# A change to a kernel

A Trainium2 kernel in raw Bass. Each change is traced through the code before it is run; then its result is given, and at the end why.

## The inputs

From the reference program:

~~~python
kernel_name = 'mk_prb_d1_jaxref_r4_92fa31'
~~~

The reference program's inputs, by name, type and shape:

~~~text
L0_attn_x: float32 [2, 1024, 512]
L0_attn_Wq: float32 [512, 512]
L0_attn_Wk: float32 [512, 512]
L0_attn_Wv: float32 [512, 512]
L0_attn_Wo: float32 [512, 512]
L0_ffn_router_weight: float32 [8, 512]
L0_ffn_e_score_correction_bias: float32 [8]
L0_ffn_gate_w: float32 [8, 352, 512]
L0_ffn_up_w: float32 [8, 352, 512]
L0_ffn_down_w: float32 [8, 512, 352]
L0_ffn_shared_gate_w: float32 [704, 512]
L0_ffn_shared_up_w: float32 [704, 512]
L0_ffn_shared_down_w: float32 [512, 704]
~~~

## The kernel

This version passes the check below. Parts that the changes do not touch are left out, as marked.

~~~python
import concourse.bass as bass
from concourse import mybir
from contextlib import ExitStack
# ... lines 4 to 9 stand in the diff
B, S, D = 2, 1024, 512
T = B * S
H, DK = 16, 32
P = 128
NT = T // P
KC = D // P
TBW = 512
# ... lines 17 to 23 stand in the diff
SCALE = DK ** -0.5
MASKED = -1e30
# ... lines 26 to 34 stand in the diff
            turn, at = divmod(c - lag, unroll)
            if isinstance(i, int):
                if 0 <= unroll * (i + turn) + at < count:
                    stage(i + turn, at)
            else:
                stage(i + turn, at)
    for i in range(min(first, last)):
        for c in range(unroll):
            step(i, c)
    if last > first:
# ... lines 45 to 68 stand in the diff
    def psum(name, shape):
        return ctx.enter_context(nc.psum_tensor(name, shape, F32))
# ... lines 71 to 77 stand in the diff
        x_tile = sbuf("x_tile", [P, U, D])
        stats = sbuf("stats", [P, U, 6])
        moments = sbuf("moments", [P, U, 2])
        var_eps = sbuf("var_eps", [P, U])
# ... lines 82 to 87 stand in the diff
        wv_hi = sbuf("wv_hi", [P, KC, D], F32R)
        wv_lo = sbuf("wv_lo", [P, KC, D], F32R)
        v_stage = sbuf("v_stage", [P, U, H, 2 * DK], F32R)
        ps_t = [psum(f"ps_t{n}", [P, KC, P]) for n in range(U)]
        ps_v = [psum(f"ps_v{n}", [P, D]) for n in range(U)]
        x_loaded = [sem(f"x_loaded{n}") for n in range(U)]
# ... lines 94 to 105 left out
        xn_ready = sem("xn_ready")
# ... lines 107 to 109 left out
        v_done = sem("v_done")
# ... lines 111 to 116 stand in the diff
                sp.dma_start(wv_raw[:, :, :], wv).then_inc(wv_loaded, 16)
                def load(i, c):
                    t = U * i + c
                    wait(sp, xn_ready, t - U + 1)
                    sp.dma_start(x_tile[:, c, :], x[bass.ds(t * P, P), :]).then_inc(x_loaded[c], 16)
                def save(i, c):
                    t = U * i + c
# ... lines 124 to 136 stand in the diff
            def _(pool):
                nc.gpsimd.memset(ident[:, :], 0.0).then_inc(ident_zeroed, 1)
                pool.wait_ge(ident_zeroed, 1)
                nc.gpsimd.affine_select(out=ident[:, :], in_=ident[:, :], compare_op=ALU.not_equal,
                                        fill=1.0, base=0, pattern=[[-1, P]],
                                        channel_multiplier=1).then_inc(ident_ready, 1)
            @block.vector
            def _(dve):
                def normalize(i, c):
# ... lines 146 to 152 left out
                    nc.vector.tensor_scalar(var_eps[:, c:c + 1], moments[:, c, 1:2], EPS, None,
                                            ALU.add).then_inc(var_ready, 1)
                def scale(i, c):
                    t = U * i + c
                    wait(dve, std_ready, t + 1)
# ... lines 158 to 163 stand in the diff
                def lo(i, c):
# ... lines 165 to 168 left out
                def v_lo(i, c):
                    t = U * i + c
                    wait(dve, v_hi_ready, t + 1)
                    v = v_stage[:, c]
# ... lines 173 to 178 stand in the diff
                pipeline(dve, NT, U, [(0, normalize), (0, scale), (1, lo), (2, v_lo)])
            @block.scalar
            def _(act):
# ... lines 182 to 203 left out
            def _(pe):
                pe.wait_ge(ident_ready, 1)
                def transpose(i, c):
                    t = U * i + c
                    wait(pe, xn_ready, t + 1)
                    wait(pe, lo_ready, t - U + 1)
                    for k in range(KC):
                        last = nc.tensor.transpose(ps_t[c][:, k, :], xn[:, c, k * P:(k + 1) * P],
                                                   ident[:, :])
                    last.then_inc(transposed, 1)
                def multiply(i, c):
# ... lines 215 to 223 left out
                    last.then_inc(v_done, 1)
                def first_multiply(i, c):
                    if isinstance(i, int) and i == 0 and c == 0:
# ... lines 227 to 233 stand in the diff
        CH = 2 * D // P
# ... lines 235 to 237 left out
        stage_hi = sbuf("stage_hi", [P, U, T], F32R)
        stage_lo = sbuf("stage_lo", [P, U, T], F32R)
# ... lines 240 to 244 left out
        score = sbuf("score", [P, NT, E])
        biased = sbuf("biased", [P, NT, E])
        G = E // 2
        group = sbuf("group", [P, NT, G])
        beats = sbuf("beats", [P, NT, E])
# ... lines 250 to 258 stand in the diff
        bias_loaded = sem("bias_loaded")
# ... lines 260 to 267 left out
        q_done = sem("q_done")
# ... lines 269 to 274 stand in the diff
                sp.dma_start(r_raw[:, :, :], router).then_inc(r_loaded, 16)
                sp.dma_start(bias_b[:, 0, :], bias.rearrange("(a e) -> a e", a=1).broadcast_to([P, E])).then_inc(bias_loaded, 16)
                def load(i, c):
                    t = U * i + c
                    wait(sp, w_lo_ready, t - U + 1)
                    sp.dma_start(w_raw[:, c], wqk[bass.ds(t, 1)].rearrange("a p k m -> (a p) k m")
                                 ).then_inc(w_loaded[c], 16)
# ... lines 282 to 289 stand in the diff
            @block.scalar
            def _(act):
                act.wait_ge(r_loaded, 16)
                nc.scalar.activation(r_hi[:, :, :], r_raw[:, :, :], ACT.Copy).then_inc(r_hi_ready, 1)
# ... lines 294 to 313 left out
            def _(pe):
# ... lines 315 to 330 left out
                def multiply(i, c):
                    t = U * i + c
                    wait(pe, w_lo_ready, t + 1)
                    for n in range(NTB):
                        wait(pe, q_lo_ready, NTB * (t - 1) + n + 1)
                        j = 0
                        for k in range(KC):
                            for a, b in ((w_hi, xt_hi), (w_lo, xt_hi), (w_hi, xt_lo)):
                                last = nc.tensor.matmul(ps_q[n][:, :], a[:, c, k, :],
                                                        b[:, k, n * TBW:(n + 1) * TBW],
                                                        start=(j == 0), stop=(j == 3 * KC - 1))
# ... lines 342 to 347 stand in the diff
                nc.vector.tensor_tensor(r_lo[:, :, :], r_raw[:, :, :], r_hi[:, :, :].bitcast(F32),
# ... lines 349 to 364 left out
                def then(instruction):
                    steps[0] += 1
                    instruction.then_inc(routing, 1)
# ... lines 368 to 373 stand in the diff
                        if e:
# ... lines 375 to 394 left out
                for j in range(2):
# ... lines 396 to 412 stand in the diff
    STEPS = B * H * NB
    QT = S // P
    ROWS = 3 * DK
    VW = 2 * DK + 2
# ... lines 417 to 425 left out
        first = max(0, (kt - 4 * qb) * P)
# ... lines 427 to 429 left out
    with ExitStack() as ctx:
        sbuf, psum, sem = allocator(nc, ctx)
# ... lines 432 to 451 left out
        head_loaded = [sem(f"head_loaded{n}") for n in range(HS)]
        row_saved = [sem(f"row_saved{n}") for n in range(HS)]
# ... lines 454 to 459 stand in the diff
# ... lines 460 to 475 left out
        with nc.Block() as block:
            @block.sync
            def _(sp):
                def load_head(i, c):
# ... lines 480 to 488 left out
# ... lines 489 to 494 stand in the diff
                    sp.dma_start(row_dram[bass.ds(g, 1), :].rearrange("a (t q) -> (a t) q", t=QT),
                                 row_stage[:, c, :].bitcast(F32)).then_inc(row_saved[c], 16)
# ... lines 497 to 503 stand in the diff
                nc.gpsimd.memset(eye[:, :], 0.0).then_inc(consts_zeroed, 1)
                pool.wait_ge(consts_zeroed, 2)
# ... lines 506 to 612 left out
            def _(pe):
# ... lines 614 to 670 left out
                def turn_o(i, c):
# ... lines 672 to 681 left out
                    last.then_inc(o_turned, 1)
# ... lines 683 to 703 stand in the diff
# ... lines 704 to 706 left out
        y_done = sem("a_y_done")
        added = sem("a_added")
        with nc.Block() as block:
# ... lines 710 to 720 stand in the diff
                nc.scalar.activation(wo_hi[:, :, :], wo_raw[:, :, :], ACT.Copy).then_inc(wo_hi_ready, 1)
                def hi(i, c):
                    t = U * i + c
                    wait(act, turned, t + 1)
                    wait(act, y_done, t - U + 1)
                    nc.scalar.activation(a_hi[:, c], ps_t[c][:, :, :], ACT.Copy).then_inc(hi_ready, 1)
                pipeline(act, NT, U, [(0, hi)])
            @block.vector
            def _(dve):
# ... lines 730 to 736 stand in the diff
                    wait(dve, hi_ready, t + 1)
                    nc.vector.tensor_tensor(a_lo[:, c], ps_t[c][:, :, :], a_hi[:, c].bitcast(F32),
                                            ALU.subtract).then_inc(lo_ready, 1)
                def add(i, c):
# ... lines 741 to 751 stand in the diff
# ... lines 752 to 759 left out
                def multiply(i, c):
# ... lines 761 to 769 left out
# ... lines 770 to 780 stand in the diff
        g_hi = sbuf("g_hi", [P, U, KC, F], F32R)
# ... lines 782 to 786 left out
        silu = sbuf("silu", [P, 2, TBW])
        hid = sbuf("hid", [P, 1, TBW])
        hid_hi = sbuf("hid_hi", [P, NF, TBW], F32R)
        hid_lo = sbuf("hid_lo", [P, NF, TBW], F32R)
        ps_g = [psum(f"ps_g{n}", [P, TBW]) for n in range(2)]
        ps_u = [psum(f"ps_u{n}", [P, TBW]) for n in range(2)]
        ps_y = [psum(f"ps_y{n}", [P, D]) for n in range(4)]
# ... lines 794 to 798 left out
        silu_ready = sem("silu_ready")
        hid_ready = sem("hid_ready")
        hid_hi_ready = sem("hid_hi_ready")
        hid_lo_ready = sem("hid_lo_ready")
# ... lines 803 to 808 stand in the diff
            @block.sync
            def _(sp):
                def load(i, c):
                    e = U * i + c
                    wait(sp, w_lo_ready, 4 * e)
                    for raw, src in ((g_raw, gate), (u_raw, up)):
                        sp.dma_start(raw[:, :, :], src[bass.ds(e, 1)].rearrange("a p k f -> (a p) k f")
                                     ).then_inc(loaded, 16)
                    rows = down[bass.ds(e, 1)].rearrange("a f d -> (a f) d")
# ... lines 818 to 828 stand in the diff
# ... lines 829 to 831 left out
            def _(act):
# ... lines 833 to 838 left out
                def chunks(i, c, tb):
                    e = U * i + c
                    for k, (f0, w) in enumerate(FCH):
# ... lines 842 to 846 left out
                        wait(act, hid_ready, n + 1)
                        wait(act, y_done, 4 * (NTB * e + tb))
                        nc.scalar.activation(hid_hi[0:w, k, :], hid[0:w, 0, :], ACT.Copy).then_inc(hid_hi_ready, 1)
# ... lines 850 to 856 stand in the diff
# ... lines 857 to 860 left out
                def add(e, i, c, tb):
# ... lines 862 to 871 stand in the diff
                        for k, (f0, w) in enumerate(FCH):
# ... lines 873 to 877 left out
                            nc.vector.tensor_tensor(hid[0:w, 0, :], ps_u[s][0:w, :], silu[0:w, s, :],
                                                    ALU.mult).then_inc(hid_ready, 1)
                            wait(dve, hid_hi_ready, n + 1)
                            nc.vector.tensor_tensor(hid_lo[0:w, k, :], hid[0:w, 0, :],
# ... lines 882 to 888 stand in the diff
                    e = U * i + c
                    wait(pe, w_lo_ready, 4 * (e + 1))
                    for tb in range(NTB):
# ... lines 892 to 907 left out
                        for q in range(4):
# ... lines 909 to 911 left out
                            for k, (f0, w) in enumerate(FCH):
                                for a, b in ((hid_hi, d_hi), (hid_hi, d_lo), (hid_lo, d_hi)):
                                    last = nc.tensor.matmul(ps_y[q][:, :], a[0:w, k, q * P:(q + 1) * P],
                                                            b[0:w, c, k, :], start=(j == 0),
# ... lines 916 to 922 stand in the diff
    import numpy as np
    import concourse.bacc as bacc
    from concourse.bass_utils import run_bass_kernel_spmd
    def by_partition(w):
# ... lines 927 to 935 stand in the diff
        d=L0_ffn_down_w, sg=L0_ffn_shared_gate_w, su=L0_ffn_shared_up_w,
        sd=L0_ffn_shared_down_w).items()}
    arrays = {
        "x": a["x"].reshape(T, D),
        "wqk": np.concatenate([columns(a["wq"].T), columns(a["wk"].T)]),
        "wv": by_partition(a["wv"].T),
# ... lines 942 to 956 stand in the diff
~~~

## The check

Each version is built for the chip and then run in the instruction-level simulator with its race detector on. The run must end, and the outputs must be finite and agree with the reference within bounds. A version can fail by a data race, a semaphore race, a deadlock, NaN or inf, wrong values, a read of memory that it has not written, or a refusal by the build. The simulator fills memory that was never written with NaN and refuses most reads of bytes that still belong to an earlier tile.

## Change 1, to the kernel above

~~~diff
--- before.py
+++ after.py
@@ -4,6 +4,7 @@
 F32 = mybir.dt.float32
 F32R = mybir.dt.float32r
 BF16 = mybir.dt.bfloat16
+I32 = mybir.dt.int32
 ALU = mybir.AluOpType
 ACT = mybir.ActivationFunctionType
 AX = mybir.AxisListType
@@ -17,7 +18,8 @@
 NTB = T // TBW
 E, F = 8, 352
 NSH = 2
-NBLK = E + NSH
+NST = (2 * T + E * (P - 1)) // P
+NSLOT = NST * P
 FCH = [(0, 128), (128, 128), (256, 96)]
 EPS = 1e-5
 ROUTE_SCALE = 2.5
@@ -26,9 +28,9 @@
 def wait(eng, sem, value):
     if not (isinstance(value, int) and value <= 0):
         eng.wait_ge(sem, value)
-def pipeline(eng, count, unroll, stages):
+def pipeline(eng, count, unroll, stages, back=0):
     deepest = max(lag for lag, _ in stages)
-    first = max(1, -(-deepest // unroll))
+    first = max(1, -(-(deepest + back) // unroll))
     last = count // unroll
     def step(i, c):
         for lag, stage in stages:
@@ -45,24 +47,36 @@
         with eng.Fori(first, last) as i:
             for c in range(unroll):
                 step(i, c)
-    for c in range(deepest):
+    for c in range(count - unroll * last + deepest):
         step(last + c // unroll, c % unroll)
-def moe_attention_kernel(nc, x, wqk, wv, wo, router, bias, gate, up, down, out):
-    q_hi = nc.dram_tensor("qk_hi", [2 * D, T], F32, kind="Internal").ap()
-    q_lo = nc.dram_tensor("qk_lo", [2 * D, T], F32, kind="Internal").ap()
+def moe_attention_kernel(nc, x, wqk, wv, wo, router, bias, gate, up, down, sgate, sup, sdown, out):
+    qk_hi = nc.dram_tensor("qk_hi", [2 * D, T], F32, kind="Internal").ap()
+    qk_lo = nc.dram_tensor("qk_lo", [2 * D, T], F32, kind="Internal").ap()
     v_dram = nc.dram_tensor("v_heads", [H, P, NT, 2 * DK], F32, kind="Internal").ap()
     row_dram = nc.dram_tensor("max_rows", [2 * H, S], F32, kind="Internal").ap()
+    xn_dram = nc.dram_tensor("xn_rows", [T + P, D], F32, kind="Internal").ap()
+    slots_dram = nc.dram_tensor("slots", [NSLOT, 2], F32, kind="Internal").ap()
     with ExitStack() as ctx:
-        xt_hi = ctx.enter_context(nc.sbuf_tensor("xt_hi", [P, KC, T], F32R))
-        xt_lo = ctx.enter_context(nc.sbuf_tensor("xt_lo", [P, KC, T], F32R))
         ident = ctx.enter_context(nc.sbuf_tensor("ident", [P, P], F32))
-        cw = ctx.enter_context(nc.sbuf_tensor("cw", [P, NT, NBLK], F32))
-        norm_phase(nc, x, wv, xt_hi, xt_lo, ident, v_dram)
-        project_phase(nc, wqk, router, bias, xt_hi, xt_lo, ident, cw, q_hi, q_lo)
-        acc = ctx.enter_context(nc.sbuf_tensor("acc", [P, NT, D], F32))
-        attend_phase(nc, ident, q_hi, q_lo, v_dram, row_dram, acc)
-        out_phase(nc, x, wo, ident, acc)
-        ffn_phase(nc, gate, up, down, xt_hi, xt_lo, cw, acc, out)
+        slot_of = ctx.enter_context(nc.sbuf_tensor("slot_of", [P, NT, 2], I32))
+        entry = ctx.enter_context(nc.sbuf_tensor("entry", [P, NT, 2, 2], F32))
+        slot_table = ctx.enter_context(nc.sbuf_tensor("slot_table", [P, NST, 2], F32))
+        expert_of = ctx.enter_context(nc.sbuf_tensor("expert_of", [P, NST], I32))
+        with nc.sbuf_tensor("xt_hi", [P, KC, T], F32R) as xt_hi, \
+                nc.sbuf_tensor("xt_lo", [P, KC, T], F32R) as xt_lo:
+            norm_phase(nc, x, wv, xt_hi, xt_lo, ident, v_dram, xn_dram, out)
+            project_phase(nc, wqk, router, bias, xt_hi, xt_lo, ident, slot_of, entry, slot_table,
+                          expert_of, qk_hi, qk_lo)
+            shared_phase(nc, x, sgate, sup, sdown, xt_hi, xt_lo, slot_of, entry, slot_table,
+                         slots_dram, out)
+        g_sb = ctx.enter_context(nc.sbuf_tensor("g_sb", [P, E * KC, F], F32))
+        u_sb = ctx.enter_context(nc.sbuf_tensor("u_sb", [P, E * KC, F], F32))
+        with nc.sbuf_tensor("attended", [P, NT, D], F32) as attended:
+            attend_phase(nc, ident, qk_hi, qk_lo, v_dram, row_dram, gate, up, g_sb, u_sb, attended)
+            with nc.sbuf_tensor("d_sb", [P, E * len(FCH), D], F32) as d_sb:
+                out_phase(nc, wo, down, ident, attended, d_sb, out)
+                routed_phase(nc, ident, g_sb, u_sb, d_sb, slot_table, expert_of, xn_dram, attended,
+                             out)
 def allocator(nc, ctx):
     def sbuf(name, shape, dt=F32):
         return ctx.enter_context(nc.sbuf_tensor(name, shape, dt))
@@ -71,7 +85,7 @@
     def sem(name):
         return ctx.enter_context(nc.semaphore(name))
     return sbuf, psum, sem
-def norm_phase(nc, x, wv, xt_hi, xt_lo, ident, v_dram):
+def norm_phase(nc, x, wv, xt_hi, xt_lo, ident, v_dram, xn_dram, out):
     with ExitStack() as ctx:
         sbuf, psum, sem = allocator(nc, ctx)
         U = 2
@@ -82,6 +96,7 @@
         std = sbuf("std", [P, U])
         rstd = sbuf("rstd", [P, U])
         xn = sbuf("xn", [P, U, D])
+        zeros = sbuf("zeros", [P, D])
         tile_hi = sbuf("tile_hi", [P, U, KC, P], F32R)
         tile_lo = sbuf("tile_lo", [P, U, KC, P], F32R)
         wv_raw = sbuf("wv_raw", [P, KC, D])
@@ -111,6 +126,9 @@
         v_hi_ready = sem("v_hi_ready")
         v_lo_ready = sem("v_lo_ready")
         passed = sem("passed")
+        xn_stored = [sem(f"xn_stored{n}") for n in range(U)]
+        zeros_ready = sem("zeros_ready")
+        zeros_stored = sem("zeros_stored")
         with nc.Block() as block:
             @block.sync
             def _(sp):
@@ -124,13 +142,22 @@
                     wait(sp, lo_ready, t + 1)
                     sp.dma_start(xt_hi[:, :, bass.ds(t * P, P)].bitcast(F32), tile_hi[:, c].bitcast(F32)).then_inc(xt_saved[c], 16)
                     sp.dma_start(xt_lo[:, :, bass.ds(t * P, P)].bitcast(F32), tile_lo[:, c].bitcast(F32)).then_inc(xt_saved[c], 16)
+                def store_xn(i, c):
+                    t = U * i + c
+                    wait(sp, xn_ready, t + 1)
+                    sp.dma_start(xn_dram[bass.ds(t * P, P), :], xn[:, c, :]).then_inc(xn_stored[c], 16)
                 def store_v(i, c):
                     t = U * i + c
                     wait(sp, v_lo_ready, t + 1)
                     sp.dma_start(v_dram[:, :, bass.ds(t, 1), :].rearrange("h p t d -> p h (t d)"),
                                  v_stage[:, c].bitcast(F32)).then_inc(v_stored[c], 16)
-                pipeline(sp, NT, U, [(0, load), (2, save), (3, store_v)])
+                sp.wait_ge(zeros_ready, 1)
+                sp.dma_start(xn_dram[T:, :], zeros[:, :]).then_inc(zeros_stored, 16)
+                sp.dma_start(out[T:, :], zeros[:, :]).then_inc(zeros_stored, 16)
+                pipeline(sp, NT, U, [(0, load), (1, store_xn), (2, save), (3, store_v)])
+                sp.wait_ge(zeros_stored, 32)
                 for n in range(U):
+                    sp.wait_ge(xn_stored[n], 16 * (NT // U))
                     sp.wait_ge(v_stored[n], 16 * (NT // U))
                     sp.wait_ge(xt_saved[n], 32 * (NT // U))
             @block.gpsimd
@@ -158,6 +185,7 @@
                     nc.vector.reciprocal(rstd[:, c:c + 1], std[:, c:c + 1]).then_inc(rstd_ready, 1)
                     wait(dve, rstd_ready, t + 1)
                     wait(dve, transposed, t - U + 1)
+                    wait(dve, xn_stored[c], 16 * i)
                     nc.vector.tensor_scalar(xn[:, c, :], x_tile[:, c, :], moments[:, c, 0:1],
                                             rstd[:, c:c + 1], ALU.subtract,
                                             ALU.mult).then_inc(xn_ready, 1)
@@ -173,6 +201,7 @@
                     nc.vector.tensor_tensor(v[:, :, DK:], ps_v[c][:, :].rearrange("p (h d) -> p h d", h=H),
                                             v[:, :, 0:DK].bitcast(F32),
                                             ALU.subtract).then_inc(v_lo_ready, 1)
+                nc.vector.memset(zeros[:, :], 0.0).then_inc(zeros_ready, 1)
                 dve.wait_ge(wv_hi_ready, 1)
                 nc.vector.tensor_tensor(wv_lo[:, :, :], wv_raw[:, :, :], wv_hi[:, :, :].bitcast(F32),
                                         ALU.subtract).then_inc(wv_lo_ready, 1)
@@ -227,7 +256,8 @@
                         pe.wait_ge(wv_lo_ready, 1)
                     multiply(i, c)
                 pipeline(pe, NT, U, [(0, transpose), (1, first_multiply)])
-def project_phase(nc, wqk, router, bias, xt_hi, xt_lo, ident, cw, q_hi, q_lo):
+def project_phase(nc, wqk, router, bias, xt_hi, xt_lo, ident, slot_of, entry, slot_table,
+                  expert_of, qk_hi, qk_lo):
     with ExitStack() as ctx:
         sbuf, psum, sem = allocator(nc, ctx)
         U = 2
@@ -250,9 +280,26 @@
         rank = sbuf("rank", [P, NT, E])
         chosen = sbuf("chosen", [P, NT, E])
         total = sbuf("total", [P, NT])
+        weight = sbuf("weight", [P, NT, E])
+        earlier = sbuf("earlier", [P, P])
+        ones = sbuf("ones", [P, P])
+        tile_no = sbuf("tile_no", [P, NST, 1])
+        pads = sbuf("pads", [P, 1], I32)
+        tokens = sbuf("tokens", [P, NT], I32)
+        tile_int = sbuf("tile_int", [P, NST], I32)
+        n_tiles = sbuf("n_tiles", [P, 1, E])
+        first_tile = sbuf("first_tile", [P, 1, E])
+        over = sbuf("over", [P, E, NT])
+        started = sbuf("started", [P, NST, E])
+        expert_f = sbuf("expert_f", [P, NST])
+        slot = sbuf("slot", [P, NT, E])
+        slot_a = sbuf("slot_a", [P, NT])
+        slot_b = sbuf("slot_b", [P, NT])
         ps_q = [psum(f"ps_q{n}", [P, TBW]) for n in range(NTB)]
         ps_r = psum("ps_r", [P, TBW])
         ps_s = psum("ps_s", [P, NT, E])
+        ps_rank = psum("ps_rank", [P, NT, E])
+        ps_count = psum("ps_count", [P, 1, E])
         w_loaded = [sem(f"w_loaded{n}") for n in range(U)]
         stored = [sem(f"stored{n}") for n in range(U)]
         r_loaded = sem("r_loaded")
@@ -269,6 +316,10 @@
         q_hi_ready = sem("q_hi_ready")
         q_lo_ready = sem("q_lo_ready")
         routing = sem("routing")
+        consts_zeroed = sem("r_consts_zeroed")
+        consts_ready = sem("r_consts_ready")
+        chosen_ready = sem("chosen_ready")
+        ranks_done = sem("ranks_done")
         with nc.Block() as block:
             @block.sync
             def _(sp):
@@ -282,8 +333,8 @@
                 def store(i, c):
                     t = U * i + c
                     wait(sp, q_lo_ready, NTB * (t + 1))
-                    sp.dma_start(q_hi[bass.ds(t * P, P), :], stage_hi[:, c].bitcast(F32)).then_inc(stored[c], 16)
-                    sp.dma_start(q_lo[bass.ds(t * P, P), :], stage_lo[:, c].bitcast(F32)).then_inc(stored[c], 16)
+                    sp.dma_start(qk_hi[bass.ds(t * P, P), :], stage_hi[:, c].bitcast(F32)).then_inc(stored[c], 16)
+                    sp.dma_start(qk_lo[bass.ds(t * P, P), :], stage_lo[:, c].bitcast(F32)).then_inc(stored[c], 16)
                 pipeline(sp, CH, U, [(0, load), (2, store)])
                 for n in range(U):
                     sp.wait_ge(stored[n], 32 * (CH // U))
@@ -342,6 +393,34 @@
                                 j += 1
                         last.then_inc(q_done, 1)
                 pipeline(pe, CH, U, [(0, multiply)])
+                pe.wait_ge(chosen_ready, 1)
+                pe.wait_ge(consts_ready, 5)
+                nc.tensor.matmul(ps_rank[:, :, :], earlier[:, :], chosen[:, :, :], start=True,
+                                 stop=False)
+                for t in range(NT - 1):
+                    later = NT - 1 - t
+                    nc.tensor.matmul(ps_rank[:, t + 1:, :], ones[:, :],
+                                     chosen[:, t:t + 1, :].broadcast_to([P, later, E]),
+                                     start=False, stop=(t == NT - 2))
+                for t in range(NT):
+                    last = nc.tensor.matmul(ps_count[:, :, :], ones[:, :], chosen[:, t:t + 1, :],
+                                            start=(t == 0), stop=(t == NT - 1))
+                last.then_inc(ranks_done, 1)
+            @block.gpsimd
+            def _(pool):
+                nc.gpsimd.memset(ones[:, :], 1.0).then_inc(consts_zeroed, 1)
+                pool.wait_ge(consts_zeroed, 1)
+                nc.gpsimd.affine_select(out=earlier[:, :], in_=ones[:, :], compare_op=ALU.is_gt,
+                                        fill=0.0, base=0, pattern=[[1, P]],
+                                        channel_multiplier=-1).then_inc(consts_ready, 1)
+                nc.gpsimd.iota(tokens[:, :], pattern=[[P, NT]], base=0,
+                               channel_multiplier=1).then_inc(consts_ready, 1)
+                nc.gpsimd.iota(tile_int[:, :], pattern=[[1, NST]], base=0,
+                               channel_multiplier=0).then_inc(consts_ready, 1)
+                nc.gpsimd.iota(pads[:, :], pattern=[[0, 1]], base=T,
+                               channel_multiplier=1).then_inc(consts_ready, 1)
+                pool.wait_ge(consts_ready, 4)
+                nc.gpsimd.tensor_copy(tile_no[:, :, 0], tile_int[:, :]).then_inc(consts_ready, 1)
             @block.vector
             def _(dve):
                 dve.wait_ge(r_hi_ready, 1)
@@ -368,6 +447,8 @@
                     dve.wait_ge(routing, steps[0])
                 def each(ap, n):
                     return ap.broadcast_to([P, NT, n])
+                def column(ap):
+                    return ap[:, :].rearrange("p (t a) -> p t a", a=1)
                 def top2(value, n, flag):
                     for e in range(n):
                         other = value[:, :, e:e + 1]
@@ -396,17 +477,58 @@
                     then(nc.vector.tensor_tensor(pairs[:, :, :, j], pairs[:, :, :, j],
                                                  group[:, :, :], ALU.mult))
                 top2(biased, E, chosen[:, :, :])
-                then(nc.vector.tensor_tensor(chosen[:, :, :], chosen[:, :, :], score[:, :, :],
+                dve.sem_inc(chosen_ready, 1)
+                then(nc.vector.tensor_tensor(weight[:, :, :], chosen[:, :, :], score[:, :, :],
                                              ALU.mult))
-                then(nc.vector.reduce_sum(total[:, :], chosen[:, :, :], AX.X))
+                then(nc.vector.reduce_sum(total[:, :], weight[:, :, :], AX.X))
                 then(nc.vector.tensor_scalar(total[:, :], total[:, :], 1e-20, None, ALU.add))
                 then(nc.vector.reciprocal(total[:, :], total[:, :]))
                 then(nc.vector.tensor_scalar(total[:, :], total[:, :], ROUTE_SCALE, None, ALU.mult))
-                then(nc.vector.tensor_tensor(cw[:, :, 0:E], chosen[:, :, :],
-                                             total[:, :].rearrange("p (t a) -> p t a", a=1)
-                                             .broadcast_to([P, NT, E]), ALU.mult))
-                then(nc.vector.memset(cw[:, :, E:], 1.0))
-def attend_phase(nc, ident, q_hi, q_lo, v_dram, row_dram, attended):
+                then(nc.vector.tensor_tensor(weight[:, :, :], weight[:, :, :], each(column(total), E),
+                                             ALU.mult))
+                dve.wait_ge(ranks_done, 1)
+                dve.wait_ge(consts_ready, 5)
+                then(nc.vector.tensor_scalar(total[:, :], tile_no[:, 0:NT, 0], float(P), None,
+                                             ALU.mult))
+                then(nc.vector.tensor_tensor(
+                    over[:, :, :], ps_count[:, :, :].rearrange("p a e -> p e a")
+                    .broadcast_to([P, E, NT]),
+                    total[:, :].rearrange("p (a t) -> p a t", a=1).broadcast_to([P, E, NT]),
+                    ALU.is_gt))
+                then(nc.vector.reduce_sum(n_tiles[:, 0, :], over[:, :, :], AX.X))
+                then(nc.vector.memset(first_tile[:, :, 0:1], 0.0))
+                for e in range(1, E):
+                    then(nc.vector.tensor_tensor(first_tile[:, :, e:e + 1], first_tile[:, :, e - 1:e],
+                                                 n_tiles[:, :, e - 1:e], ALU.add))
+                then(nc.vector.tensor_tensor(started[:, :, :], tile_no[:, :, :]
+                                             .broadcast_to([P, NST, E]),
+                                             first_tile[:, :, :].broadcast_to([P, NST, E]),
+                                             ALU.is_ge))
+                then(nc.vector.reduce_sum(expert_f[:, :], started[:, :, :], AX.X))
+                then(nc.vector.tensor_scalar(expert_f[:, :], expert_f[:, :], -1.0, None, ALU.add))
+                then(nc.vector.tensor_copy(expert_of[:, :], expert_f[:, :]))
+                then(nc.vector.tensor_scalar(first_tile[:, :, :], first_tile[:, :, :], float(P), None,
+                                             ALU.mult))
+                then(nc.vector.tensor_tensor(slot[:, :, :], ps_rank[:, :, :],
+                                             first_tile[:, :, :].broadcast_to([P, NT, E]), ALU.add))
+                for fill, pick, into in ((-1.0, ALU.max, slot_b), (float(NSLOT), ALU.min, slot_a)):
+                    then(nc.vector.tensor_scalar(rank[:, :, :], slot[:, :, :], -fill, None, ALU.add))
+                    then(nc.vector.tensor_tensor(rank[:, :, :], rank[:, :, :], chosen[:, :, :],
+                                                 ALU.mult))
+                    then(nc.vector.tensor_scalar(rank[:, :, :], rank[:, :, :], fill, None, ALU.add))
+                    then(nc.vector.tensor_reduce(into[:, :], rank[:, :, :], AX.X, pick))
+                for n, of in enumerate((slot_a, slot_b)):
+                    then(nc.vector.tensor_tensor(beats[:, :, :], slot[:, :, :], each(column(of), E),
+                                                 ALU.is_equal))
+                    then(nc.vector.tensor_tensor(beats[:, :, :], beats[:, :, :], weight[:, :, :],
+                                                 ALU.mult))
+                    then(nc.vector.reduce_sum(entry[:, :, n, 1], beats[:, :, :], AX.X))
+                    then(nc.vector.tensor_copy(slot_of[:, :, n], of[:, :]))
+                    then(nc.vector.tensor_copy(entry[:, :, n, 0].bitcast(I32), tokens[:, :]))
+                then(nc.vector.memset(slot_table[:, :, 1], 0.0))
+                then(nc.vector.tensor_copy(slot_table[:, :, 0].bitcast(I32),
+                                           pads[:, :].broadcast_to([P, NST])))
+def attend_phase(nc, ident, q_hi, q_lo, v_dram, row_dram, gate, up, g_sb, u_sb, attended):
     HS = 4
     NB = 12
     U = HS * NB
@@ -454,6 +576,7 @@
         row_loaded = [sem(f"row_loaded{n}") for n in range(HS)]
         consts_ready = sem("consts_ready")
         consts_zeroed = sem("consts_zeroed")
+        experts_loaded = sem("experts_loaded")
         m_done = sem("m_done")
         m_read = sem("m_read")
         max_ready = sem("max_ready")
@@ -489,6 +612,11 @@
                     sp.dma_start(vs[:, c, :, 0:2 * DK].bitcast(F32),
                                  v_dram[bass.ds(h, 1), :, b * QT:(b + 1) * QT, :]
                                  .rearrange("h p t d -> (h p) t d")).then_inc(head_loaded[c], 16)
+                def load_experts(i, c):
+                    g = HS * i + c
+                    for dst, src in ((g_sb, gate), (u_sb, up)):
+                        sp.dma_start(dst[:, bass.ds(g, 1), :], src[bass.ds(g, 1)]
+                                     .rearrange("a p f -> p a f")).then_inc(experts_loaded, 16)
                 def save_row(i, c):
                     g = HS * i + c
                     wait(sp, row_ready, g + 1)
@@ -497,7 +625,9 @@
                     wait(sp, row_saved[c], 16 * (i + 1))
                     sp.dma_start(qs[ROWS:ROWS + 1, c, :].bitcast(F32), row_dram[bass.ds(g, 1), :]
                                  ).then_inc(row_loaded[c], 16)
-                pipeline(sp, B * H, HS, [(0, load_head), (2, save_row)])
+                pipeline(sp, B * H, HS, [(0, load_head), (1, load_experts), (2, save_row)])
+                assert E * KC == B * H
+                sp.wait_ge(experts_loaded, 32 * E * KC)
             @block.gpsimd
             def _(pool):
                 nc.gpsimd.memset(late[:, :], 0.0).then_inc(consts_zeroed, 1)
@@ -683,21 +813,25 @@
                 pipeline(pe, STEPS, U, [(0, maximum),
                                                 (AHEAD, score), (AHEAD + 3, value), (AHEAD + 6, turn_o),
                                                 (NB + 1, turn_row)])
-def out_phase(nc, x, wo, ident, acc):
+def out_phase(nc, wo, down, ident, attended, d_sb, out):
     with ExitStack() as ctx:
         sbuf, psum, sem = allocator(nc, ctx)
         U = 2
-        wo_raw = sbuf("wo_raw", [P, KC, D])
+        work = sbuf("work", [P, 2 * U, D])
+        wo_raw = work
         wo_hi = sbuf("wo_hi", [P, KC, D], F32R)
         wo_lo = sbuf("wo_lo", [P, KC, D], F32R)
-        x_tile = sbuf("x_res", [P, U, D])
-        a_tile = sbuf("a_tile", [P, U, D])
+        x_tile = work[:, 0:U, :]
+        a_tile = work[:, U:2 * U, :]
+        y_tile = sbuf("y_tile", [P, U, D])
         a_hi = sbuf("a_hi", [P, U, KC, P], F32R)
         a_lo = sbuf("a_lo", [P, U, KC, P], F32R)
         ps_t = [psum(f"ps_at{n}", [P, KC, P]) for n in range(U)]
         ps_y = [psum(f"ps_ay{n}", [P, D]) for n in range(U)]
         x_loaded = [sem(f"xr_loaded{n}") for n in range(U)]
+        y_stored = [sem(f"y_stored{n}") for n in range(U)]
         wo_loaded = sem("wo_loaded")
+        down_loaded = sem("down_loaded")
         wo_hi_ready = sem("wo_hi_ready")
         wo_lo_ready = sem("wo_lo_ready")
         tile_ready = sem("a_tile_ready")
@@ -710,11 +844,26 @@
             @block.sync
             def _(sp):
                 sp.dma_start(wo_raw[:, :, :], wo).then_inc(wo_loaded, 16)
+                TAIL = FCH[-1][1]
+                for e in range(E):
+                    at = len(FCH) * e
+                    sp.dma_start(d_sb[:, at:at + 2, :], down[e, 0:2 * P, :]
+                                 .rearrange("(k p) d -> p k d", p=P)).then_inc(down_loaded, 16)
+                    sp.dma_start(d_sb[0:TAIL, at + 2, :], down[e, 2 * P:F, :]
+                                 ).then_inc(down_loaded, 16)
+                sp.wait_ge(wo_lo_ready, 1)
                 def load(i, c):
                     t = U * i + c
                     wait(sp, added, t - U + 1)
-                    sp.dma_start(x_tile[:, c, :], x[bass.ds(t * P, P), :]).then_inc(x_loaded[c], 16)
-                pipeline(sp, NT, U, [(0, load)])
+                    sp.dma_start(x_tile[:, c, :], out[bass.ds(t * P, P), :]).then_inc(x_loaded[c], 16)
+                def store(i, c):
+                    t = U * i + c
+                    wait(sp, added, t + 1)
+                    sp.dma_start(out[bass.ds(t * P, P), :], y_tile[:, c, :]).then_inc(y_stored[c], 16)
+                pipeline(sp, NT, U, [(0, load), (3, store)])
+                sp.wait_ge(down_loaded, 32 * E)
+                for n in range(U):
+                    sp.wait_ge(y_stored[n], 16 * (NT // U))
             @block.scalar
             def _(act):
                 act.wait_ge(wo_loaded, 16)
@@ -730,7 +879,7 @@
                 def copy(i, c):
                     t = U * i + c
                     wait(dve, turned, t - U + 1)
-                    nc.vector.tensor_copy(a_tile[:, c, :], acc[:, bass.ds(t, 1), :]
+                    nc.vector.tensor_copy(a_tile[:, c, :], attended[:, bass.ds(t, 1), :]
                                           .rearrange("p a d -> p (a d)")).then_inc(tile_ready, 1)
                 def lo(i, c):
                     t = U * i + c
@@ -741,11 +890,13 @@
                     t = U * i + c
                     wait(dve, y_done, t + 1)
                     wait(dve, x_loaded[c], 16 * (i + 1))
-                    nc.vector.tensor_tensor(acc[:, bass.ds(t, 1), :].rearrange("p a d -> p (a d)"),
-                                            ps_y[c][:, :], x_tile[:, c, :], ALU.add).then_inc(added, 1)
+                    wait(dve, y_stored[c], 16 * i)
+                    nc.vector.tensor_tensor(y_tile[:, c, :], ps_y[c][:, :], x_tile[:, c, :],
+                                            ALU.add).then_inc(added, 1)
                 dve.wait_ge(wo_hi_ready, 1)
                 nc.vector.tensor_tensor(wo_lo[:, :, :], wo_raw[:, :, :], wo_hi[:, :, :].bitcast(F32),
                                         ALU.subtract).then_inc(wo_lo_ready, 1)
+                dve.wait_ge(wo_lo_ready, 1)
                 pipeline(dve, NT, U, [(0, copy), (1, lo), (2, add)])
             @block.tensor
             def _(pe):
@@ -770,11 +921,12 @@
                     last.then_inc(y_done, 1)
                 pe.wait_ge(wo_lo_ready, 1)
                 pipeline(pe, NT, U, [(0, turn), (1, multiply)])
-def ffn_phase(nc, gate, up, down, xt_hi, xt_lo, cw, acc, out):
+def shared_phase(nc, x, gate, up, down, xt_hi, xt_lo, slot_of, entry, slot_table, slots_dram, out):
     with ExitStack() as ctx:
         sbuf, psum, sem = allocator(nc, ctx)
         U = 2
         NF = len(FCH)
+        acc = sbuf("acc", [P, NT, D])
         g_raw = sbuf("g_raw", [P, KC, F])
         u_raw = sbuf("u_raw", [P, KC, F])
         d_raw = sbuf("d_raw", [P, NF, D])
@@ -803,6 +955,10 @@
         y_done = sem("y_done")
         added = sem("added")
         stored = sem("out_stored")
+        x_loaded = sem("acc_loaded")
+        pads_stored = sem("pads_stored")
+        entries_stored = sem("entries_stored")
+        table_loaded = sem("table_loaded")
         WEIGHTS = ((g_raw, g_hi, g_lo), (u_raw, u_hi, u_lo), (d_raw, d_hi, d_lo))
         TAIL = FCH[-1][1]
         with nc.Block() as block:
@@ -818,11 +974,28 @@
                     sp.dma_start(d_raw[:, 0:2, :], rows[0:2 * P, :].rearrange("(k p) d -> p k d", p=P)
                                  ).then_inc(loaded, 16)
                     sp.dma_start(d_raw[0:TAIL, 2, :], rows[2 * P:F, :]).then_inc(loaded, 16)
-                pipeline(sp, NBLK, U, [(0, load)])
-                sp.wait_ge(added, NBLK * NT)
+                sp.dma_start(slots_dram.rearrange("(j p) a -> p j a", p=P), slot_table[:, :, :]
+                             ).then_inc(pads_stored, 16)
+                pipeline(sp, NSH, U, [(0, load)])
+                sp.dma_start(acc[:, :, :], x.rearrange("(t p) d -> p t d", p=P)).then_inc(x_loaded, 16)
+                sp.wait_ge(added, NSH * NT)
                 for t in range(NT):
                     sp.dma_start(out[t * P:(t + 1) * P, :], acc[:, t, :]).then_inc(stored, 16)
                 sp.wait_ge(stored, 16 * NT)
+            @block.gpsimd
+            def _(pool):
+                pool.wait_ge(pads_stored, 16)
+                n = 0
+                for t in range(NT):
+                    for k in range(2):
+                        nc.gpsimd.indirect_dma_start(
+                            slots_dram, bass.IndirectOffsetOnAxis(slot_of[:, t, k:k + 1], 0),
+                            entry[:, t, k, :], None).then_inc(entries_stored, 16)
+                        n += 16
+                pool.wait_ge(entries_stored, n)
+                pool.dma_start(slot_table[:, :, :], slots_dram.rearrange("(j p) a -> p j a", p=P)
+                               ).then_inc(table_loaded, 16)
+                pool.wait_ge(table_loaded, 16)
             def weight_parts(c):
                 for raw, hi, lo in WEIGHTS[:2]:
                     yield raw[:, :, :], hi[:, c], lo[:, c]
@@ -850,7 +1023,7 @@
                 def block_e(i, c):
                     for tb in range(NTB):
                         chunks(i, c, tb)
-                pipeline(act, NBLK, U, [(0, split), (1, block_e)])
+                pipeline(act, NSH, U, [(0, split), (1, block_e)])
             @block.vector
             def _(dve):
                 def split(i, c):
@@ -862,10 +1035,9 @@
                     for q in range(4):
                         t = 4 * tb + q
                         wait(dve, y_done, NT * e + t + 1)
-                        nc.vector.scalar_tensor_tensor(out=acc[:, t, :], in0=ps_y[q][:, :],
-                                                       scalar=cw[:, t, bass.ds(e, 1)],
-                                                       in1=acc[:, t, :], op0=ALU.mult,
-                                                       op1=ALU.add).then_inc(added, 1)
+                        wait(dve, added, NT * (e - 1) + t + 1)
+                        nc.vector.tensor_tensor(acc[:, t, :], ps_y[q][:, :], acc[:, t, :],
+                                                ALU.add).then_inc(added, 1)
                 def block_e(i, c):
                     e = U * i + c
                     for tb in range(NTB):
@@ -882,7 +1054,8 @@
                                                     hid_hi[0:w, k, :].bitcast(F32),
                                                     ALU.subtract).then_inc(hid_lo_ready, 1)
                         add(e, i, c, tb)
-                pipeline(dve, NBLK, U, [(0, split), (1, block_e)])
+                dve.wait_ge(x_loaded, 16)
+                pipeline(dve, NSH, U, [(0, split), (1, block_e)])
             @block.tensor
             def _(pe):
                 def block_e(i, c):
@@ -916,7 +1089,144 @@
                                                             stop=(j == 3 * NF - 1))
                                     j += 1
                             last.then_inc(y_done, 1)
-                pipeline(pe, NBLK, U, [(0, block_e)])
+                pipeline(pe, NSH, U, [(0, block_e)])
+def routed_phase(nc, ident, g_sb, u_sb, d_sb, slot_table, expert_of, xn_dram, work, out):
+    with ExitStack() as ctx:
+        sbuf, psum, sem = allocator(nc, ctx)
+        U = 4
+        NF = len(FCH)
+        rows = sbuf("rows", [P, U], I32)
+        xg = work[:, 0:U, :]
+        y = work[:, U:2 * U, :]
+        xg_t = work[:, 2 * U:3 * U, :].rearrange("p u (k t) -> p u k t", k=KC)
+        silu = sbuf("silu_r", [P, U, F])
+        hid = sbuf("hid_r", [P, U, F])
+        hid_t = sbuf("hid_t", [P, U, NF, P])
+        ps_t = psum("ps_xt", [P, KC, P])
+        ps_g = [psum(f"ps_rg{n}", [P, TBW]) for n in range(2)]
+        ps_u = [psum(f"ps_ru{n}", [P, TBW]) for n in range(2)]
+        ps_h = psum("ps_ht", [P, NF, P])
+        ps_y = [psum(f"ps_ry{n}", [P, D]) for n in range(2)]
+        rows_ready = sem("rows_ready")
+        gathered = [sem(f"gathered{n}") for n in range(U)]
+        x_turned = sem("x_turned")
+        x_ready = sem("x_ready")
+        gu_done = sem("gu_done")
+        silu_ready = sem("rsilu_ready")
+        hid_ready = sem("rhid_ready")
+        h_turned = sem("h_turned")
+        h_ready = sem("h_ready")
+        y_done = sem("ry_done")
+        y_ready = sem("y_ready")
+        scattered = sem("scattered")
+        passed = sem("r_passed")
+        with nc.Block() as block:
+            @block.gpsimd
+            def _(pool):
+                def gather(i, c):
+                    j = U * i + c
+                    wait(pool, x_turned, j - U + 1)
+                    wait(pool, rows_ready, j + 1)
+                    pool.sem_inc(passed, 1)
+                    nc.gpsimd.indirect_dma_start(
+                        xg[:, c, :], None, xn_dram,
+                        bass.IndirectOffsetOnAxis(rows[:, c:c + 1], 0)).then_inc(gathered[c], 16)
+                def scatter(i, c):
+                    j = U * i + c
+                    wait(pool, scattered, 16 * j)
+                    wait(pool, y_ready, j + 1)
+                    pool.sem_inc(passed, 1)
+                    nc.gpsimd.indirect_dma_start(
+                        out, bass.IndirectOffsetOnAxis(rows[:, c:c + 1], 0), y[:, c, :], None,
+                        compute_op=ALU.add).then_inc(scattered, 16)
+                pipeline(pool, NST, U, [(0, gather), (U - 1, scatter)])
+                pool.wait_ge(scattered, 16 * NST)
+            @block.scalar
+            def _(act):
+                def turn_x(i, c):
+                    j = U * i + c
+                    wait(act, x_turned, j + 1)
+                    wait(act, gu_done, j - U + 1)
+                    nc.scalar.activation(xg_t[:, c], ps_t[:, :, :], ACT.Copy).then_inc(x_ready, 1)
+                def gate_unit(i, c):
+                    j = U * i + c
+                    wait(act, gu_done, j + 1)
+                    wait(act, hid_ready, j - U + 1)
+                    nc.scalar.activation(silu[:, c, :], ps_g[c % 2][:, 0:F], ACT.Silu
+                                         ).then_inc(silu_ready, 1)
+                pipeline(act, NST, U, [(0, turn_x), (1, gate_unit)], back=U)
+            @block.vector
+            def _(dve):
+                def row_numbers(i, c):
+                    j = U * i + c
+                    wait(dve, scattered, 16 * (j - U + 1))
+                    nc.vector.tensor_copy(rows[:, c:c + 1],
+                                          slot_table[:, bass.ds(j, 1), 0].bitcast(I32)
+                                          ).then_inc(rows_ready, 1)
+                def hidden(i, c):
+                    j = U * i + c
+                    wait(dve, silu_ready, j + 1)
+                    wait(dve, h_turned, j - U + 1)
+                    nc.vector.tensor_tensor(hid[:, c, :], ps_u[c % 2][:, 0:F], silu[:, c, :],
+                                            ALU.mult).then_inc(hid_ready, 1)
+                def turn_h(i, c):
+                    j = U * i + c
+                    wait(dve, h_turned, j + 1)
+                    wait(dve, y_done, j - U + 1)
+                    nc.vector.tensor_copy(hid_t[:, c, 0:2, :], ps_h[:, 0:2, :]).then_inc(h_ready, 1)
+                    w = FCH[-1][1]
+                    nc.vector.tensor_copy(hid_t[0:w, c, 2, :], ps_h[0:w, 2, :]).then_inc(h_ready, 1)
+                def weigh(i, c):
+                    j = U * i + c
+                    wait(dve, y_done, j + 1)
+                    wait(dve, scattered, 16 * (j - U + 1))
+                    nc.vector.tensor_scalar(y[:, c, :], ps_y[c % 2][:, :],
+                                            slot_table[:, bass.ds(j, 1), 1], None,
+                                            ALU.mult).then_inc(y_ready, 1)
+                pipeline(dve, NST, U, [(0, row_numbers), (1, hidden), (2, turn_h), (2, weigh)], back=U)
+            @block.tensor
+            def _(pe):
+                def turn_x(i, c):
+                    j = U * i + c
+                    wait(pe, gathered[c], 16 * (i + 1))
+                    wait(pe, x_ready, j)
+                    for k in range(KC):
+                        last = nc.tensor.transpose(ps_t[:, k, :], xg[:, c, k * P:(k + 1) * P],
+                                                   ident[:, :])
+                    last.then_inc(x_turned, 1)
+                def expert(j):
+                    return pe.value_load(expert_of[0:1, bass.ds(j, 1)], min_val=0, max_val=E - 1)
+                def gate_up(i, c):
+                    j = U * i + c
+                    e = expert(j)
+                    wait(pe, x_ready, j + 1)
+                    wait(pe, hid_ready, j - 1)
+                    for ps, w in ((ps_g, g_sb), (ps_u, u_sb)):
+                        for k in range(KC):
+                            last = nc.tensor.matmul(
+                                ps[c % 2][:, 0:F], xg_t[:, c, k, :],
+                                w[:, bass.ds(e * KC + k, 1), :].rearrange("p a f -> p (a f)"),
+                                start=(k == 0), stop=(k == KC - 1))
+                    last.then_inc(gu_done, 1)
+                def turn_h(i, c):
+                    j = U * i + c
+                    wait(pe, hid_ready, j + 1)
+                    wait(pe, h_ready, 2 * j)
+                    for k, (f0, w) in enumerate(FCH):
+                        last = nc.tensor.transpose(ps_h[0:w, k, :], hid[:, c, f0:f0 + w], ident[:, :])
+                    last.then_inc(h_turned, 1)
+                def down(i, c):
+                    j = U * i + c
+                    e = expert(j)
+                    wait(pe, h_ready, 2 * (j + 1))
+                    wait(pe, y_ready, j - 1)
+                    for k, (f0, w) in enumerate(FCH):
+                        last = nc.tensor.matmul(
+                            ps_y[c % 2][:, :], hid_t[0:w, c, k, :],
+                            d_sb[0:w, bass.ds(e * NF + k, 1), :].rearrange("p a d -> p (a d)"),
+                            start=(k == 0), stop=(k == NF - 1))
+                    last.then_inc(y_done, 1)
+                pipeline(pe, NST, U, [(2, turn_h), (0, turn_x), (1, gate_up), (2, down)], back=U)
 def kernel(L0_attn_x, L0_attn_Wq, L0_attn_Wk, L0_attn_Wv, L0_attn_Wo, L0_ffn_router_weight,
            L0_ffn_e_score_correction_bias, L0_ffn_gate_w, L0_ffn_up_w, L0_ffn_down_w,
            L0_ffn_shared_gate_w, L0_ffn_shared_up_w, L0_ffn_shared_down_w):
@@ -927,9 +1237,10 @@
         return w.reshape(KC, P, -1).transpose(1, 0, 2)
     def columns(w):
         return w.reshape(KC, P, D // P, P).transpose(2, 1, 0, 3)
-    def expert_in(w, shared):
-        w = np.concatenate([w, shared.reshape(NSH, F, D)])
-        return w.reshape(NBLK, F, KC, P).transpose(0, 3, 2, 1)
+    def blocks_in(w):
+        return w.reshape(-1, F, KC, P).transpose(0, 3, 2, 1)
+    def pieces_in(w):
+        return w.reshape(E, F, KC, P).transpose(0, 2, 3, 1).reshape(E * KC, P, F)
     a = {k: np.asarray(v) for k, v in dict(
         x=L0_attn_x, wq=L0_attn_Wq, wk=L0_attn_Wk, wv=L0_attn_Wv, wo=L0_attn_Wo,
         r=L0_ffn_router_weight, b=L0_ffn_e_score_correction_bias, g=L0_ffn_gate_w, u=L0_ffn_up_w,
@@ -942,15 +1253,18 @@
         "wo": by_partition(a["wo"].T),
         "router": by_partition(a["r"].T),
         "bias": a["b"],
-        "gate": expert_in(a["g"], a["sg"]),
-        "up": expert_in(a["u"], a["su"]),
-        "down": np.concatenate([a["d"].transpose(0, 2, 1), a["sd"].T.reshape(NSH, F, D)]),
+        "gate": pieces_in(a["g"]),
+        "up": pieces_in(a["u"]),
+        "down": a["d"].transpose(0, 2, 1),
+        "sgate": blocks_in(a["sg"]),
+        "sup": blocks_in(a["su"]),
+        "sdown": a["sd"].T.reshape(NSH, F, D),
     }
     arrays = {k: np.ascontiguousarray(v) for k, v in arrays.items()}
     nc = bacc.Bacc("TRN2", target_bir_lowering=False, num_devices=1)
     ins = [nc.dram_tensor(f"in_{k}", v.shape, mybir.dt.from_np(v.dtype), kind="ExternalInput").ap()
            for k, v in arrays.items()]
-    out = nc.dram_tensor("out", [T, D], F32, kind="ExternalOutput").ap()
+    out = nc.dram_tensor("out", [T + P, D], F32, kind="ExternalOutput").ap()
     moe_attention_kernel(nc, *ins, out)
     r = run_bass_kernel_spmd(nc, [{f"in_{k}": v for k, v in arrays.items()}], core_ids=[0])
-    return r.results[0]["out"].reshape(B, S, D)
+    return r.results[0]["out"][:T].reshape(B, S, D)
~~~

### Trace

1. Hunks in order.
- Constants: `NST = (2*T + E*(P-1)) // P`, `NSLOT`; `NBLK` goes.
- `pipeline`: `back` raises `first`; the epilogue covers a remainder.
- Top function: `xn_dram`, `slots_dram`; SBUF `slot_of`, `entry`, `slot_table`, `expert_of`, `g_sb`, `u_sb`, `attended`, `d_sb`; phases reordered.
- `norm_phase`: `zeros`, `store_xn`, semaphores `xn_stored`, `zeros_ready`, `zeros_stored`.
- `project_phase`: `ps_rank`, `ps_count`, Pool constants, slot arithmetic on VectorE.
- `attend_phase`: `load_experts`, `experts_loaded`.
- `out_phase`: `work` aliases `wo_raw`, `x_tile`, `a_tile`; `d_sb` loads; reads and writes `out`.
- `shared_phase` (old `ffn_phase`): `acc` local, loaded from `x` on `x_loaded`; Pool scatters `entry`.
- `routed_phase`: new, 39 tiles, U = 4.
- Host: weight layouts, `out` has T + P rows.

2. `pipeline`. For 39 tiles and U = 4, `last` = 9 and the remainder is 3. The epilogue runs 3 + deepest steps, and `0 <= unroll * (i + turn) + at < count` drops tile 39 and above. With `back=4` and deepest 2, `first` = 2, so symbolic trips start at j = 8, and a lag-2 stage at j = 6. The wait `j - U + 1` is then 3 or more. NST = 5112 // 128 = 39, which bounds the sum of rounded-up counts.

3. `norm_phase`. Could `sp.wait_ge(zeros_ready, 1)` stall SP? VectorE issues `nc.vector.memset(zeros[:, :], 0.0)` first, ahead of every wait shown, so it does not. Trip t = 2: `wait(dve, xn_stored[0], 16)` needs `store_xn(0)`. SP issues that after load 1, on `xn_ready >= 1`, which scale 0 gives. Load 2 needs only `xn_ready >= 1`. No cycle is present. Each `xn_stored[c]` has one DMA in flight at a time, because the next scale of that slot waits for it.

4. `project_phase`, matmuls. `chosen_ready` is raised by `dve.sem_inc` after `then`, which waits on `routing`, so `chosen` has landed. `earlier[q, p]` is 1 where p - q > 0, hence `earlier.T @ chosen` counts lower partitions. Later tiles add `ones` times tile t. The first matmul starts the whole `ps_rank`; the rest accumulate on set bits. `ps_count` starts only after the rank group is finished, so its `first_mm` harms nothing even if the bank is shared. With `ps_q` (4), `ps_r`, `ps_s`, `ps_rank` and `ps_count`, eight banks suffice.

5. Does VectorE waiting on `ranks_done` block PE's `multiply`? The routing statements end the VectorE body, so any VectorE pipeline there lies in left-out lines 349 to 364, before them. No printed cycle exists.

6. Slot arithmetic. `over` has one PSUM input, `ps_count`; `total` is in SBUF. The Trainium skill's PSUM page allows VectorE one tensor input from PSUM, so this is legal. A count of 129 exceeds 0 and 128, giving 2 tiles. `slot_a` takes the minimum with fill NSLOT, `slot_b` the maximum with fill -1. A non-chosen expert whose slot coincides adds weight 0. Pad entries are T + p, distinct per partition and inside T + P rows.

7. Space at `out_phase`. Persistent: 512 + 128 + 256 + 312 + 156 = 1364. `g_sb` and `u_sb`: 2 * 45056 = 90112. `attended` 32768, `d_sb` 49152. Sum 173396. Phase: `work`, `wo_hi`, `wo_lo` 3 * 8192, `y_tile`, `a_hi`, `a_lo` 3 * 4096, together 36864. Total 210260, against about 208 KiB = 212992. It fits by about 2,600 bytes. `attend_phase` buffers are left out, so that total cannot be formed.

8. `shared_phase`, SP order. The pads store comes first, then `pipeline(sp, NSH, U, [(0, load)])`, then `sp.dma_start(acc[:, :, :], ...).then_inc(x_loaded, 16)`. NSH = 2, U = 2: `first` = 1, `last` = 1, and the epilogue is empty, so SP runs load(0, 0) and load(0, 1) as plain integers.
- e = 0: `wait(sp, w_lo_ready, 4 * e)` has value 0 and emits nothing. Four DMAs start on `loaded`.
- e = 1: the value is 4, so SP stands at `w_lo_ready >= 4`.

9. Who raises `w_lo_ready`? VectorE and ScalarE each have a `split`. The bodies are left out at 833 to 838 and 857 to 860. The semaphore's name, the hi-on-ScalarE and lo-on-VectorE division in `project_phase` and `out_phase`, and the `split` on VectorE place the low part, a subtraction, on VectorE. The new Pool body does not raise it, and SP and PE only wait on it in printed lines.

10. What does VectorE do before `split(0)`? The added lines are `dve.wait_ge(x_loaded, 16)` and then `pipeline(dve, NSH, U, [(0, split), (1, block_e)])`. VectorE therefore executes no split until `x_loaded` is 16. The only increment of `x_loaded` ("acc_loaded") is the `acc` DMA, which SP issues after load(0, 1).

Values at the stall: `loaded` 64, `w_lo_ready` 0, `x_loaded` 0. SP needs 4 of `w_lo_ready`; VectorE needs 16 of `x_loaded`. Each engine has one instruction stream, so neither can step past its wait. ScalarE may write the high parts of expert 0, yet its hidden-layer work needs PE, and PE stands at `w_lo_ready >= 4`. Pool's scatters finish by themselves and release nothing. The cycle closes on every schedule.

11. Remaining places, briefly. The 32 Pool scatters into `slots_dram` run unordered, but their slots are distinct; whether the detector compares actual rows is not shown. In `out_phase` SP waits for `wo_lo_ready` before reusing `work`, and VectorE does too before `copy`. `d_sb` loads are waited by `down_loaded` at 32 * E.

12. `routed_phase`: `row_numbers(4)` waits for `scattered >= 16`. Scatter 0 follows gather 3, which needs only `rows_ready >= 4`. `weigh(0)` on VectorE precedes `row_numbers(4)`, so no cycle arises there. `ps_g[c % 2]` reuse waits `hid_ready >= j - 1`, which covers tile j - 2.

13. Weighing. The mutual wait between SP and VectorE in `shared_phase` is certain on every schedule, given that VectorE's `split` makes the low weights. It is met after `norm_phase` and `project_phase`, where nothing failing was found. A build refusal, from the unseen `attend_phase` space, or a report on the scatters is only possible. The forecast is a deadlock.

Verdict before the run: it deadlocks (chance of passing: 4 in 100).

### Result

The version deadlocked.

~~~text
DeadlockException: Deadlock detected!
simulate(): machine quiescent with 49 timeline(s) still parked — deadlock:
  core 0 I-1307: parked on SemWait { wait: SyncWait { sync_type: semaphore, id: 152, ant_name: Some("ffn_w_lo"), wait_mode: sem_ge_imm, wait_value: Some(4), wait_reg: None }, receive_overhead_ns: 0 }
  core 0 I-1440: parked on SemWait { wait: SyncWait { sync_type: semaphore, id: 150, ant_name: Some("ffn_loaded"), wait_mode: sem_ge_imm, wait_value: Some(128), wait_reg: None }, receive_overhead_ns: 8 }
  core 0 I-1586: parked on SemWait { wait: SyncWait { sync_type: semaphore, id: 162, ant_name: Some("acc_loaded"), wait_mode: sem_ge_imm, wait_value: Some(16), wait_reg: None }, receive_overhead_ns: 11 }
[cut]
~~~

## Trying a fix

Steps 8 to 10 found this. I-1307 is SP's wait for `ffn_w_lo` at 4; I-1586 is VectorE's for `acc_loaded` at 16. I-1440, on `ffn_loaded` at 128, is likely ScalarE awaiting block 1; the rest is cut. The `acc` load must precede SP's blocking wait.

~~~diff
--- before.py
+++ after.py
@@ -977,6 +977,6 @@
                 sp.dma_start(slots_dram.rearrange("(j p) a -> p j a", p=P), slot_table[:, :, :]
                              ).then_inc(pads_stored, 16)
+                sp.dma_start(acc[:, :, :], x.rearrange("(t p) d -> p t d", p=P)).then_inc(x_loaded, 16)
                 pipeline(sp, NSH, U, [(0, load)])
-                sp.dma_start(acc[:, :, :], x.rearrange("(t p) d -> p t d", p=P)).then_inc(x_loaded, 16)
                 sp.wait_ge(added, NSH * NT)
                 for t in range(NT):
~~~

The `acc` load then depends on no wait of its block, so `x_loaded` reaches 16, VectorE enters `split`, and SP's wait for 4 can be met. Buffers and counts stay the same, and `acc` is touched by nobody before its load. The first fault may have hidden others: the 32 unordered scatters into `slots_dram`, and all of `attend_phase`, `out_phase` and `routed_phase`, which have not yet run. The printed waits there show no cycle. Chance of passing: 77 in 100.

The patched version passed the check.

The run confirms the cure: SP and VectorE both get past their waits, and nothing of the change is given up. It was not run on a chip. Two points need correcting. "must precede": moving VectorE's wait into `add` would also break the cycle. "which have not yet run" does not hold for the scatters: in their block they need only `pads_stored`, which SP's first DMA raises ahead of the stall.

## Why change 1 failed

The rule comes from the code: each engine runs its own stream in order, so an increment behind an unmet wait cannot help to meet that wait. The old `ffn_phase` had no `x_loaded`: `acc` was filled by `out_phase`, so no such wait held VectorE before its `split`. On a chip (not run) the same waits cannot be met; the Trainium skill's page on debugging hangs names unsatisfiable semaphore waits as a cause.

The trace in hindsight. The trace's forecast was right, and for the real cause. Step 10 decided it, with step 8 giving SP's order. Recounted and agreeing: 5112 // 128 = 39, 210260 bytes with about 2,600 left, `loaded` 64 and the 32 scatters.

Step 9 rested on left-out `split` bodies and inferred that VectorE raises `w_lo_ready`; the stall and the repair bear it out. Step 10 explained ScalarE's idleness by PE; the wait for 128 indicates that it likely stops earlier, at its second `split`.

The patched version keeps the scatters and the `attend_phase` buffers, so the check objects to neither; the pass settles nothing about the chip.

To carry over. When a change adds a wait to one engine's stream, find the increment that meets it and check every wait ahead of that increment in its own engine's stream, including those inside a prefetch loop, for dependence, direct or through another engine, on an increment that the held engine issues after the new wait.
